# Modulated two-layer block: attention, expert feed-forward, second mixing and feed-forward

A Trainium2 kernel in raw Bass, and a series of changes to it. Each change is traced through the code, then its result is given.

The kernel programs the five engines directly inside one block, and semaphores order all work across engines and most of it within an engine. Attention walks 16 units (4 query chunks by 4 head groups): the tensor engine forms the products for the maxima, the scores and the weighted sums in PSUM banks, the scalar engine takes exponentials, the vector engine reduces, and the pool engine splits maxima and adds results into `x`. The sync engine loads query parts into four `qst` slots and stores the split maxima beside them. The expert feed-forward then loops over 4 chunks of 14 hidden tiles, with double-buffered `sig`, `tmul` and `hid` and one `yt` buffer that every chunk reuses. Later normalisations, the second mixing and a last feed-forward update the same `x` in SBUF.

## The inputs

The reference program's inputs, by name, type and shape:

~~~text
L0_attn_x: float32 [1, 2048, 256]
L0_attn_Wq: float32 [256, 256]
L0_attn_bq: float32 [256]
L0_attn_Wk: float32 [256, 256]
L0_attn_bk: float32 [256]
L0_attn_Wv: float32 [256, 256]
L0_attn_bv: float32 [256]
L0_ffn_router_w: float32 [8, 256]
L0_ffn_gate_w: float32 [8, 256, 176]
L0_ffn_up_w: float32 [8, 256, 176]
L0_ffn_down_w: float32 [8, 176, 256]
L0_ffn_s_gate_w: float32 [256, 352]
L0_ffn_s_gate_b: float32 [352]
L0_ffn_s_up_w: float32 [256, 352]
L0_ffn_s_up_b: float32 [352]
L0_ffn_s_down_w: float32 [352, 256]
L0_ffn_s_down_b: float32 [256]
L0_c: float32 [1, 256]
L0_wmod: float32 [256, 1536]
L1_attn_A_l: float32 [32, 32]
L1_attn_r_l: float32 [1]
L1_attn_B_l: float32 [32, 32]
L1_attn_C_l: float32 [32, 32]
L1_ffn_weight: float32 [256, 256]
L1_ffn_bias: float32 [256]
L1_c: float32 [1, 256]
L1_wmod: float32 [256, 1536]
~~~

## The kernel

This version passes the check below. Parts that the changes do not touch are left out, as marked.

~~~python
import struct
from contextlib import ExitStack
import concourse.bass as bass
import numpy as np
from concourse import mybir
F32 = mybir.dt.float32
BF16 = mybir.dt.bfloat16
ALU = mybir.AluOpType
ACT = mybir.ActivationFunctionType
AX = mybir.AxisListType
P = 128
T, D = 2048, 256
KT = D // P
NT = T // P
CH = 512
NC = T // CH
TPC = CH // P
H, DH = 16, 16
G = 4
NG = H // G
NU = NC * NG
MT = T // P
BLK = 6
KR = BLK * DH
NM = 3
Q_PART = (0, 0, 1, 0, 2, 1)
K_PART = (0, 1, 0, 2, 0, 1)
VW = 32
E, I, SI = 8, 176, 352
IE = E * I // P
IA = E * I + SI
NI = -(-IA // P)
LAST = IA - (NI - 1) * P
DX = 32
EPS = 1e-5
LEAD = 4
MI = G * TPC
def build(nc, x_in, wq, bq, wk, bk, wv, bv, routerT, gate_w, up_w, down_w, sg_w, sg_b, su_w, su_b,
# ... lines 39 to 42 left out
    def region(nbytes):
        at = top[0]
        top[0] += -(-nbytes // 32) * 32
        assert top[0] <= nc.sbuf_usable_end, top[0]
        return at
    def at(name, shape, dt, offset):
        return nc.alloc_sbuf_tensor_at(name, shape, dt, offset=offset)
    def new(name, shape, dt=F32):
        n = int(np.prod(shape[1:])) * (2 if dt == BF16 else 4)
        return at(name, shape, dt, region(n))
    with ctx:
# ... lines 54 to 59 left out
        GCA, GSA, GA, GB = range(4)
# ... lines 61 to 101 left out
        wq_sb = at("wq_sb", [P, KT, D], F32, v_reg + 30720)
        wg_sb = at("wg_sb", [P, KT, IA], F32, k_reg)
        wu_sb = at("wu_sb", [P, KT, IA], F32, k_reg + 16384)
        wd_sb = at("wd_sb", [P, NI, D], F32, k_reg + 32768)
        hid = at("hid", [P, 2, CH], F32, k_reg + 49152)
        sig = at("sig", [P, 2, CH], F32, k_reg + 49152 + 4096)
        tmul = at("tmul", [P, 2, CH], F32, k_reg + 49152 + 8192)
        yt = at("yt", [P, TPC, D], F32, k_reg + 49152 + 12288)
        sel = at("sel", [E, E * I], F32, qp_reg)
        ceT = at("ceT", [E, T], F32, qp_reg + 5632)
        lg = at("lg", [P, NT, E], F32, qp_reg + 13824)
        pr = at("pr", [P, NT, E], F32, qp_reg + 13824 + 512)
        rank = at("rank", [P, NT, E], F32, qp_reg + 13824 + 1024)
        r16 = at("r16", [P, NT], F32, qp_reg + 13824 + 1536)
# ... lines 116 to 120 left out
        RGA = 4
# ... lines 122 to 135 left out
        ps = ctx.enter_context(nc.psum_tensor("ps", [P, 8, CH], F32))
        names = {}
        def sem(name):
            names[name] = ctx.enter_context(nc.semaphore(name))
            return names[name]
# ... lines 141 to 172 left out
        kd = nc.dram_tensor("k_parts", (3, D, T), BF16, kind="Internal").ap()
        qd = nc.dram_tensor("q_parts", (3, D, T), BF16, kind="Internal").ap()
        x_v = x_in.rearrange("(t p) d -> p t d", p=P)
        out_v = out.rearrange("(t p) d -> p t d", p=P)
        def ln(n, c):
            return NC * n + c
        @block.sync
        def _(sp):
# ... lines 181 to 186 left out
            def store_parts(src, dst, ft, c, sem_):
                cols = slice(CH * c, CH * (c + 1))
                sp.dma_start(dst[:, P * ft:P * (ft + 1), cols].rearrange("a p n -> p a n"),
                             src[:, ft, :, cols]).then_inc(sem_, 16)
            def load_k(g, sem_):
                for b in range(BLK):
                    sp.dma_start(kst[DH * b:DH * (b + 1), G * g:G * (g + 1), :],
                                 kd[K_PART[b]].rearrange("(h d) n -> d h n", d=DH)[:, G * g:G * (g + 1), :]
                                 ).then_inc(sem_, 16)
            def load_q(g, c):
                for b in range(BLK):
                    sp.dma_start(qst[DH * b:DH * (b + 1), g, :, :],
                                 qd[Q_PART[b]].rearrange("(h d) n -> d h n", d=DH)[:, G * g:G * (g + 1), bass.ts(c, CH)]
                                 ).then_inc(q_in, 16)
            def store_max(slot):
                for m in range(NM):
                    sp.dma_start(qst[KR + m:KR + m + 1, slot, :, :].rearrange("p k (j n) -> p (k j) n", j=TPC),
                                 nmp[:, m, :]).then_inc(nm_in, 16)
            for c in range(NC):
                for ft in range(KT):
# ... lines 207 to 210 left out
            for c in range(NC):
# ... lines 212 to 214 left out
                if c == 0:
                    sp.wait_ge(qd_out, 16 * KT)
                    load_q(0, 0)
                    load_k(1, kst_in[1])
                    sp.wait_ge(q_in, 16 * BLK)
                    load_q(1, 0)
                    sp.wait_ge(q_in, 16 * BLK * 2)
            load_k(2, kst_in[2])
            load_k(3, kst_in[2])
            sp.wait_ge(qd_out, 16 * KT * NC)
            sp.wait_ge(nm_s, 1)
            store_max(0)
            sp.wait_ge(nm_in, 16 * NM)
            for v in range(2, G):
                load_q(v, 0)
                sp.wait_ge(q_in, 16 * BLK * (v + 1))
                sp.wait_ge(nm_s, v)
                store_max(v - 1)
                sp.wait_ge(nm_in, 16 * NM * v)
            for v in range(G, NU):
                c, g = v // NG, v % NG
                sp.wait_ge(sc_ps, G * MT * (v - NG + 1))
                load_q(g, c)
                sp.wait_ge(q_in, 16 * BLK * (v + 1))
                sp.wait_ge(nm_s, v)
                store_max((v - 1) % NG)
                sp.wait_ge(nm_in, 16 * NM * v)
            sp.wait_ge(nm_s, NU)
            store_max(NG - 1)
            sp.wait_ge(sc_ps, G * MT * (NU - 3))
            sp.dma_start(wg_sb[:, :, 0:E * I].rearrange("p k (e i) -> p k e i", e=E)[:, 0],
                         gate_w.rearrange("e (k p) i -> k p e i", p=P)[0]).then_inc(ffw_in[0], 16)
            sp.dma_start(wg_sb[:, :, 0:E * I].rearrange("p k (e i) -> p k e i", e=E)[:, 1],
                         gate_w.rearrange("e (k p) i -> k p e i", p=P)[1]).then_inc(ffw_in[0], 16)
            sp.dma_start(wg_sb[:, :, E * I:IA], sg_w.rearrange("(k p) i -> p k i", p=P)).then_inc(ffw_in[0], 16)
            sp.wait_ge(sc_ps, G * MT * (NU - 2))
            sp.dma_start(wu_sb[:, :, 0:E * I].rearrange("p k (e i) -> p k e i", e=E)[:, 0],
                         up_w.rearrange("e (k p) i -> k p e i", p=P)[0]).then_inc(ffw_in[1], 16)
            sp.dma_start(wu_sb[:, :, 0:E * I].rearrange("p k (e i) -> p k e i", e=E)[:, 1],
                         up_w.rearrange("e (k p) i -> k p e i", p=P)[1]).then_inc(ffw_in[1], 16)
            sp.dma_start(wu_sb[:, :, E * I:IA], su_w.rearrange("(k p) i -> p k i", p=P)).then_inc(ffw_in[1], 16)
            sp.wait_ge(sc_ps, G * MT * (NU - 1))
            sp.dma_start(wd_sb[:, 0:IE, :], down_w.rearrange("e i d -> (e i) d").rearrange("(t p) d -> p t d", p=P)
                         ).then_inc(ffw_in[2], 16)
            sp.dma_start(wd_sb[:, IE:NI - 1, :], sd_w[0:(NI - 1 - IE) * P, :].rearrange("(t p) d -> p t d", p=P)
                         ).then_inc(ffw_in[2], 16)
            sp.dma_start(wd_sb[0:LAST, NI - 1, :], sd_w[(NI - 1 - IE) * P:SI, :]).then_inc(ffw_in[2], 16)
            sp.wait_ge(pv_s, MT * NU)
            sp.dma_start(wmod_sb[:], wmod1.rearrange("(k p) n -> p k n", p=P)).then_inc(mod1_in, 16)
            sp.wait_ge(att_s, NU)
            sp.dma_start(sdb_row[:], sd_b.unsqueeze(0).to_broadcast([P, D])).then_inc(l1_in, 16)
            sp.dma_start(b1_row[:], b1.unsqueeze(0).to_broadcast([P, D])).then_inc(l1_in, 16)
# ... lines 267 to 272 left out
        def _(pe):
            def modulation(n):
                for j in range(12):
                    for k in range(KT):
                        last = nc.tensor.matmul(ps[:, 7, j:j + 1], wmod_sb[:, k, P * j:P * (j + 1)],
                                                c_sil[n][:, k:k + 1], start=k == 0, stop=k == KT - 1)
                last.then_inc(mcol_ps, 1)
                for j in range(3):
                    for k in range(KT):
                        last = nc.tensor.matmul(ps[:, 4 + j, :], cb[:, k, :], wmod_sb[:, k, CH * j:CH * (j + 1)],
                                                start=k == 0, stop=k == KT - 1)
                last.then_inc(mrow_ps, 1)
            def transposes(n, c):
                q = ln(n, c)
                pe.wait_ge(xh_s, TPC * (q + 1))
                pe.wait_ge(hT_s, KT * q)
                for ft in range(KT):
                    for j in range(TPC):
                        last = nc.tensor.transpose(ps[:, ft, P * j:P * (j + 1)],
                                                   xh[:, q % 2, j, P * ft:P * (ft + 1)], ident[:])
                    last.then_inc(tr_ps, 1)
            def project(i, w, c, ft):
                pe.wait_ge(hT_s, KT * (c + 1))
                if i >= 2:
                    pe.wait_ge(q32_s, i - 1)
                for k in range(KT):
                    last = nc.tensor.matmul(ps[:, 2 + i % 2, :], w[:, k, P * ft:P * (ft + 1)],
                                            hT[:, k, CH * c:CH * (c + 1)], start=k == 0, stop=k == KT - 1)
                last.then_inc(proj_ps, 1)
# ... lines 302 to 329 left out
            def maxima(g, i, p, n):
                if not isinstance(n, int) or n >= 2:
                    pe.wait_ge(mx_read, n - 1)
                hd, j = i // TPC, i % TPC
                for m in range(2):
                    col = CH * (2 * p + m)
                    last = nc.tensor.matmul(ps[:, 2 * p + m, :], qst[0:KR, g, hd, P * j:P * (j + 1)],
                                            kst[0:KR, G * g + hd, col:col + CH], start=True, stop=True)
                last.then_inc(mx_ps, 1)
            def max_row(v, n_pairs):
                pe.wait_ge(nmx_s, v + 1)
                pe.wait_ge(mx_read, n_pairs)
                nc.tensor.transpose(ps[0:MI, 2, 0:P], nmx[:], ident[:]).then_inc(nmT_ps, 1)
            def unit(u, g, ahead, first=False):
                pe.wait_ge(nm_in, (u + 1) * (16 * NM))
                for t in range(MT):
                    run = (t + LEAD < MI and ahead >= 1) or (t + LEAD >= MI and ahead >= 2)
                    nxt = t + LEAD < MI
                    i = (t + LEAD) % MI
                    v, vg = (u + 1, (g + 1) % NG) if nxt else (u + 2, (g + 2) % NG)
                    if run and i == 0:
                        pe.wait_ge(q_in, (u + 3) * (16 * BLK))
                    pairs = v * (2 * MI) + 2 * i
                    if run:
                        if t == 4 and not first:
                            pe.wait_ge(oT_s, u)
                        maxima(vg, i, 0, pairs)
                    for k in range(G):
                        if k == 0 and not (first and t == 0):
                            pe.wait_ge(p_s, u * (G * MT) + G * t)
                        if k == G - 1:
                            pe.wait_ge(p_s, u * (G * MT) + G * t + 1)
                        if k == 2 and run:
                            if t == 14:
                                pe.wait_ge(nmT_s, u + 2)
                            maxima(vg, i, 1, pairs + 1)
                        nc.tensor.matmul(ps[:, 4 + k % 3, :], kst[0:KR + NM, G * g + k, P * t:P * (t + 1)],
                                         qst[0:KR + NM, g, k, :], start=True, stop=True).then_inc(sc_ps, 1)
                    if t == 3 and not first:
                        pe.wait_ge(o_s, u)
                        if ahead >= 1:
                            pe.wait_ge(mx_read, pairs + 1)
                        for j in range(TPC):
                            last = nc.tensor.transpose(ps[:, 0, P * j:P * (j + 1)], o_sb[:, P * j:P * (j + 1)], ident[:])
                        last.then_inc(oT_ps, 1)
                    if t == 13 and ahead >= 1:
                        max_row(u + 1, (u + 2) * (2 * MI) + (4 if ahead >= 2 else 0))
                    if t == 0 and not first:
                        weigh((g - 1) % NG, MT - 1)
                    if t >= 1:
                        if t == 1 and not first:
                            pe.wait_ge(o_s, u)
                        weigh(g, t - 1)
            def weigh(g, t):
                for k in range(G):
                    last = nc.tensor.matmul(ps[VW * k:VW * (k + 1), 7, :], vp[:, t, G * g + k, :], prob[:, t % 2, k, :],
                                            start=t == 0, stop=t == MT - 1)
                last.then_inc(pv_s, 1)
            pe.wait_ge(kst_in[0], 16 * BLK)
            pe.wait_ge(q_in, 16 * BLK)
            pe.wait_ge(q32_s, 2 * KT * NC)
            for i in range(MI):
                for p in range(2):
                    maxima(0, i, p, 2 * i + p)
            max_row(0, 2 * MI)
            pe.wait_ge(kst_in[1], 16 * BLK)
            pe.wait_ge(q_in, 16 * BLK * 2)
            for i in range(LEAD):
                for p in range(2):
                    if i == 0 and p == 1:
                        pe.wait_ge(nmT_s, 1)
                    maxima(1, i, p, 2 * MI + 2 * i + p)
            pe.wait_ge(v_s, MT // 2)
            pe.wait_ge(vconst, 1)
            pe.wait_ge(kst_one, 1)
            pe.wait_ge(kst_in[2], 32 * BLK)
            unit(0, 0, 2, first=True)
            with pe.Fori(0, NC - 1) as c:
                for g in range(1, NG + 1):
                    unit(c * NG + g, g % NG, 2)
            for g in range(1, NG):
                unit(NU - NG + g, g, min(2, NG - 1 - g))
            pe.wait_ge(p_s, NU * G * MT)
            weigh(NG - 1, MT - 1)
            pe.wait_ge(o_s, NU)
            pe.wait_ge(oT_s, NU - 1)
            for j in range(TPC):
                last = nc.tensor.transpose(ps[:, 0, P * j:P * (j + 1)], o_sb[:, P * j:P * (j + 1)], ident[:])
            last.then_inc(oT_ps, 1)
            pe.wait_ge(mod1_in, 16)
            pe.wait_ge(cb_ready, 2)
            modulation(1)
            pe.wait_ge(oT_s, NU)
            for c in range(NC):
                transposes(1, c)
# ... lines 425 to 440 left out
                pe.wait_ge(ffw_in[n], count)
            pe.wait_ge(mrow_ready, 2)
            with pe.Fori(0, NC) as c:
                def down(it):
                    rows = P if it < NI - 1 else LAST
                    pe.wait_ge(hid_s, c * NI + it + 1)
                    if it == 0:
                        pe.wait_ge(y_read, c)
                    for j in range(TPC):
                        last = nc.tensor.matmul(ps[:, 6 + j // 2, D * (j % 2):D * (j % 2 + 1)],
                                                hid[0:rows, it % 2, P * j:P * (j + 1)], wd_sb[0:rows, it, :],
                                                start=it == 0 and j % 2 == 0, stop=it == NI - 1, skip_group_check=True)
                    last.then_inc(hid_used, 1)
                for it in range(NI):
                    rows = P if it < NI - 1 else LAST
                    pe.wait_ge(hid_s, c * NI + max(it - 1, 0))
                    for w, b in ((wg_sb, 0), (wu_sb, 2)):
                        for k in range(KT):
                            last = nc.tensor.matmul(ps[0:rows, b + it % 2, :], w[:, k, P * it:P * it + rows],
                                                    hT[:, k, bass.ts(c, CH)], start=k == 0, stop=k == KT - 1)
                    last.then_inc(gu_ps, 1)
                    if it < IE:
                        if it == 0:
                            pe.wait_ge(hid_s, c * NI)
                        nc.tensor.matmul(ps[:, 4 + it % 2, :], sel[:, P * it:P * (it + 1)], ceT[:, bass.ts(c, CH)],
                                         start=True, stop=True).then_inc(cb_ps, 1)
                    if it >= 1:
                        down(it - 1)
                down(NI - 1)
            pe.wait_ge(y_s, NT)
            pe.wait_ge(y_read, NC)
            transposes(2, 0)
            pe.wait_ge(ux_s, 1)
            for n, w in enumerate((BT_sb, CT_sb)):
                last = nc.tensor.matmul(ps[0:DX, 2, D * n:D * (n + 1)], w[:], ux[:], start=True, stop=True)
            last.then_inc(uw_ps, 1)
# ... lines 477 to 494 left out
                    last = nc.tensor.matmul(ps[:, 5 + t % 2, 0:D], hT[:, k, P * t:P * (t + 1)], att[:, k, :],
                                            start=k == 0, stop=k == KT - 1)
                last.then_inc(za_ps, 1)
                if t == 1:
                    pe.wait_ge(xa_s, 1)
                    nc.tensor.matmul(ps[0:DX, 7, 0:D], AT_sb[:], xa[:], start=True, stop=True).then_inc(axa_ps, 1)
            def feed(c):
                pe.wait_ge(hT_s, KT * (ln(3, c) + 1))
                for j in range(TPC):
                    t = TPC * c + j
                    if t >= 2:
                        pe.wait_ge(f_read, t - 1)
                    else:
                        pe.wait_ge(uw_s, 1)
                        pe.wait_ge(relu_s, 1)
                    for k in range(KT):
                        last = nc.tensor.matmul(ps[:, 2 + t % 2, 0:D], hT[:, k, P * t:P * (t + 1)], bwT[:, k, :],
                                                start=k == 0, stop=k == KT - 1)
                    last.then_inc(f_ps, 1)
            pe.wait_ge(bwT_s, 1)
            transposes(3, 0)
            for c in range(1, NC):
                transposes(3, c)
                feed(c - 1)
            feed(NC - 1)
        @block.scalar
        def _(act):
            act.dma_start(c_col[0][:], c0.rearrange("o (k p) -> p (o k)", p=P), allow_slow_non_contiguous=True).then_inc(mod_in, 16)
            act.dma_start(wmod_sb[:], wmod0.rearrange("(k p) n -> p k n", p=P)).then_inc(mod_in, 16)
            small = [(bk_col[:], bk.rearrange("(k p) -> p k", p=P)), (bq_col[:], bq.rearrange("(k p) -> p k", p=P)),
                     (c_col[1][:], c1.rearrange("o (k p) -> p (o k)", p=P)),
                     (rw[:], routerT.rearrange("(k p) e -> p k e", p=P)),
                     (AT_sb[:], AT), (BT_sb[:], BT), (CT_sb[:], CT), (r_col[:], r_l.unsqueeze(0).to_broadcast([P, 1]))]
            for dst, src in small:
                act.dma_start(dst, src, allow_slow_non_contiguous=True).then_inc(small_in, 16)
            act.wait_ge(bias0, 1)
            n_small = len(small)
            for b_sb, b in ((bg, sg_b), (bu, su_b)):
                act.dma_start(b_sb[:, IE:NI - 1], b[0:(NI - 1 - IE) * P].rearrange("(t p) -> p t", p=P),
                              allow_slow_non_contiguous=True).then_inc(small_in, 16)
                act.dma_start(b_sb[0:LAST, NI - 1:NI], b[(NI - 1 - IE) * P:SI].unsqueeze(1)).then_inc(small_in, 16)
            act.wait_ge(mod_in, 32)
            act.wait_ge(small_in, 16 * (n_small + 4))
            for n in range(2):
                last = nc.scalar.activation(c_sil[n][:], c_col[n][:], ACT.Silu)
            last.then_inc(c_ready, 1)
            act.wait_ge(consts, 1)
            def deviation(n, c):
                q = ln(n, c)
                act.wait_ge(var_s, TPC * (q + 1))
                act.wait_ge(rs_s, q)
                nc.scalar.activation(std[:], mvs[n][:, TPC * c:TPC * (c + 1), 1], ACT.Sqrt, bias=eps[:, 0:1]).then_inc(std_s, 1)
            def modulate(n, c):
                q = ln(n, c)
                first = 0 if n % 2 == 0 else 6
                for ft in range(KT):
                    act.wait_ge(tr_ps, KT * q + ft + 1)
                    nc.scalar.activation(hT[:, ft, CH * c:CH * (c + 1)], ps[:, ft, :], ACT.Identity,
                                         scale=mcol[n // 2][:, first + 2 + ft:first + 3 + ft],
                                         bias=mcol[n // 2][:, first + ft:first + 1 + ft]).then_inc(hT_s, 1)
            def proj(i, b_col, ft):
                act.wait_ge(proj_ps, i + 1)
                if i >= 2:
                    act.wait_ge(split_s, i - 1)
                nc.scalar.activation(q32[:, i % 2, :], ps[:, 2 + i % 2, :], ACT.Identity,
                                     bias=b_col[:, ft:ft + 1]).then_inc(q32_s, 1)
# ... lines 561 to 575 left out
            def max_rows(v):
                act.wait_ge(nmT_ps, v + 1)
                act.wait_ge(nm_s, v)
                nc.scalar.activation(nm32[:], ps[0:MI, 2, 0:P], ACT.Copy).then_inc(nmT_s, 1)
            def leave_output(u):
                act.wait_ge(pv_s, (u + 1) * MT)
                act.wait_ge(oT_ps, u)
                nc.scalar.activation(o_sb[:], ps[:, 7, :], ACT.Copy).then_inc(o_s, 1)
            def leave_transposed(u):
                act.wait_ge(oT_ps, u + 1)
                act.wait_ge(att_s, u)
                nc.scalar.activation(o_tm[:].rearrange("p j k w -> p (j k w)"), ps[:, 0, :], ACT.Copy).then_inc(oT_s, 1)
            def unit(u, first, ahead):
                for t in range(MT):
                    if t == 1 and not first:
                        leave_output(u - 1)
                    if t == 4 and not first:
                        leave_transposed(u - 1)
                    if t == 14 and ahead >= 1:
                        max_rows(u + 1)
                    for k in range(G):
                        act.wait_ge(sc_ps, u * (G * MT) + G * t + k + 1)
                        if k == 0 and not (first and t < 2):
                            act.wait_ge(pv_s, u * MT + t - 1)
                        nc.scalar.activation(prob[:, t % 2, k, :], ps[:, 4 + k % 3, :], ACT.Exp,
                                             scale=DH ** -0.5).then_inc(p_s, 1)
# ... lines 602 to 615 left out
            act.wait_ge(rt, 2)
            nc.scalar.activation(pr[:], lg[:], ACT.Exp).then_inc(exp_s, 1)
            with act.Fori(0, NC) as c:
                for it in range(NI):
                    rows = P if it < NI - 1 else LAST
                    act.wait_ge(gu_ps, c * NI + it + 1)
                    act.wait_ge(hid_s, c * NI + max(it - 1, 0))
                    nc.scalar.activation(sig[0:rows, it % 2, :], ps[0:rows, it % 2, :], ACT.Silu,
                                         bias=bg[0:rows, it:it + 1]).then_inc(sig_s, 1)
            for c in range(NC):
                deviation(2, c)
                modulate(2, c)
            act.wait_ge(s1_ps, 1)
            nc.scalar.activation(att[:].rearrange("p k m -> p (k m)"), ps[:, 3, :], ACT.Relu).then_inc(relu_s, 1)
            for c in range(NC):
                deviation(3, c)
                modulate(3, c)
        @block.vector
        def _(dve):
            steps = [0]
            def then(ins):
                steps[0] += 1
                ins.then_inc(rows_step, 1)
                dve.wait_ge(rows_step, steps[0])
            dve.wait_ge(small_in, 0)
            for b_sb in (bg, bu):
                last = nc.vector.memset(b_sb[:], 0.0)
            last.then_inc(bias0, 1)
            def statistics(n, c):
                q = ln(n, c)
                if q >= 1:
                    dve.wait_ge(var_s, TPC * q)
                for j in range(TPC):
                    nc.vector.bn_stats(bn_st[:, j, :], x[:, TPC * c + j, :]).then_inc(bn_s, 1)
                dve.wait_ge(bn_s, TPC * (q + 1))
                for j in range(TPC):
                    nc.vector.bn_aggr(mvs[n][:, TPC * c + j, :], bn_st[:, j, :]).then_inc(var_s, 1)
            def normalise(n, c):
                q = ln(n, c)
                dve.wait_ge(std_s, q + 1)
                nc.vector.reciprocal(rss[n][:, TPC * c:TPC * (c + 1)], std[:]).then_inc(rs_s, 1)
                dve.wait_ge(rs_s, q + 1)
                if q >= 2:
                    dve.wait_ge(tr_ps, KT * (q - 1))
                for j in range(TPC):
                    t = TPC * c + j
                    nc.vector.tensor_scalar(xh[:, q % 2, j, :], x[:, t, :], mvs[n][:, t, 0:1], rss[n][:, t:t + 1],
                                            ALU.subtract, ALU.mult).then_inc(xh_s, 1)
            def broadcast_c(n):
                for k in range(KT):
                    last = nc.vector.tensor_copy(cb[:, k, :], c_sil[n][:, k:k + 1].to_broadcast([P, P]))
                last.then_inc(cb_ready, 1)
            def columns(n):
                dve.wait_ge(mcol_ps, n + 1)
                then(nc.vector.tensor_copy(mcol[n][:], ps[:, 7, 0:12]))
                for a in (2, 8):
                    last = nc.vector.tensor_scalar(mcol[n][:, a:a + 2], mcol[n][:, a:a + 2], 1.0, None, ALU.add)
                last.then_inc(mcol_ready, 1)
            def gate_row(dst, src, tmp):
                then(nc.vector.tensor_scalar(tmp, src, 0.0, 2.0, ALU.is_ge, ALU.mult))
                then(nc.vector.scalar_tensor_tensor(dst, src, -1.0, src, ALU.mult, ALU.max))
                then(nc.vector.tensor_scalar(dst, dst, 0.25, None, ALU.max))
                then(nc.vector.scalar_tensor_tensor(dst, tmp, -1.0, dst, ALU.add, ALU.mult))
            def modulation_rows(n, rows):
                dve.wait_ge(mrow_ps, n + 1)
                for j in range(3):
                    ins = nc.vector.tensor_copy(mrow[:, 2 * j:2 * j + 2, :].rearrange("p a d -> p (a d)"), ps[:, 4 + j, :])
                    if j < 2:
                        ins
                then(ins)
                gate_row(rows[:, GA, :], mrow[:, 2, :], rows[:, GCA, :])
                gate_row(rows[:, GB, :], mrow[:, 5, :], rows[:, GCA, :])
                then(nc.vector.scalar_tensor_tensor(rows[:, GCA, :], mrow[:, 1, :], 1.0, rows[:, GA, :], ALU.add, ALU.mult))
                then(nc.vector.tensor_tensor(rows[:, GSA, :], mrow[:, 0, :], rows[:, GA, :], ALU.mult))
            def split(i, parts, ft, c):
                b, cols = i % 2, slice(CH * c, CH * (c + 1))
                dve.wait_ge(q32_s, i + 1)
                nc.vector.tensor_copy(parts[:, ft, 0, cols], q32[:, b, :]).then_inc(hi_s, 1)
                dve.wait_ge(hi_s, i + 1)
                nc.vector.tensor_tensor(res[:, b, :], q32[:, b, :], parts[:, ft, 0, cols], ALU.subtract).then_inc(r_s, 1)
                dve.wait_ge(r_s, i + 1)
                nc.vector.tensor_copy(parts[:, ft, 1, cols], res[:, b, :]).then_inc(mid_s, 1)
                dve.wait_ge(mid_s, i + 1)
                nc.vector.tensor_tensor(parts[:, ft, 2, cols], res[:, b, :], parts[:, ft, 1, cols],
                                        ALU.subtract).then_inc(split_s, 1)
# ... lines 701 to 725 left out
            for i in range(MT // 2):
                dve.wait_ge(v_ps, i + 1)
                nc.vector.tensor_tensor(vp[:, 2 * i:2 * i + 2, :, 0:DH],
                                        ps[:, 4 + i % 2, :].rearrange("p (j h d) -> p j h d", j=2, h=H),
                                        bv_row[:].rearrange("p (h d) -> p h d", h=H).unsqueeze(1).to_broadcast([P, 2, H, DH]),
                                        ALU.add).then_inc(v_s, 1)
            def reduce_pair(i, p, n):
                dve.wait_ge(mx_ps, n + 1)
                nc.vector.tensor_reduce(mxp[:, i, p:p + 1], ps[:, 2 * p:2 * p + 2, :], AX.XY, ALU.max).then_inc(mx_read, 1)
            def negative_max(v):
                dve.wait_ge(mx_read, (v + 1) * (2 * MI))
                dve.wait_ge(nmT_ps, v)
                nc.vector.tensor_reduce(nmx[:], mxp[:], AX.X, ALU.max, negate=True).then_inc(nmx_s, 1)
            def invert_sums(u):
                dve.wait_ge(oT_s, u + 1)
                dve.wait_ge(att_s, u)
                nc.vector.reciprocal(rec[:], o_tm[:, :, :, DH]).then_inc(rec_s, 1)
            def unit(u, first, ahead):
                for t in range(MT):
                    i = (t + LEAD) % MI
                    v = u + 1 if t + LEAD < MI else u + 2
                    run = (t + LEAD < MI and ahead >= 1) or (t + LEAD >= MI and ahead >= 2)
                    if run:
                        for p in range(2):
                            if i == 0 and p == 0:
                                dve.wait_ge(nmx_s, v)
                            reduce_pair(i, p, v * (2 * MI) + 2 * i + p)
                    if t + LEAD == MI - 1 and ahead >= 1:
                        negative_max(u + 1)
                    if t == 5 and not first:
                        invert_sums(u - 1)
# ... lines 757 to 769 left out
            invert_sums(NU - 1)
            dve.wait_ge(pv_s, MT * NU)
            broadcast_c(1)
            dve.wait_ge(att_s, NU)
            columns(1)
            modulation_rows(1, rows1)
# ... lines 776 to 784 left out
            rt_n = [0]
            def rt_then(ins):
                rt_n[0] += 1
                ins.then_inc(rt, 1)
                dve.wait_ge(rt, rt_n[0])
            rt_then(nc.vector.tensor_copy(lg[:], ps[:, 2, 0:NT * E].rearrange("p (t e) -> p t e", e=E)))
# ... lines 791 to 804 left out
            rt_then(nc.vector.tensor_reduce(r16[:], lg[:], AX.X, ALU.add))
            rt_then(nc.vector.reciprocal(r16b[:], r16[:]))
            nc.vector.tensor_tensor(lg[:], lg[:], r16b[:].unsqueeze(2).to_broadcast([P, NT, E]), ALU.mult).then_inc(ce_s, 1)
            for c in range(NC):
                dve.wait_ge(ce_ps, c + 1)
                nc.vector.tensor_copy(ceT[:, CH * c:CH * (c + 1)], ps[0:E, c % 2, :]).then_inc(ceT_s, 1)
            with dve.Fori(0, NC) as c:
                for it in range(NI):
                    rows = P if it < NI - 1 else LAST
                    dve.wait_ge(sig_s, c * NI + it + 1)
                    up, sg, hd = ps[0:rows, 2 + it % 2, :], sig[0:rows, it % 2, :], hid[0:rows, it % 2, :]
                    if it < IE:
                        dve.wait_ge(hid_s, c * NI + max(it - 1, 0))
                        nc.vector.scalar_tensor_tensor(tmul[:, it % 2, :], up, bu[:, it:it + 1], sg, ALU.add, ALU.mult).then_inc(t_s, 1)
                        dve.wait_ge(t_s, c * IE + it + 1)
                        dve.wait_ge(cb_ps, c * IE + it + 1)
                        dve.wait_ge(hid_used, c * NI + max(it - 1, 0))
                        nc.vector.tensor_tensor(hd, ps[:, 4 + it % 2, :], tmul[:, it % 2, :], ALU.mult).then_inc(hid_s, 1)
                    else:
                        dve.wait_ge(hid_used, c * NI + it - 1)
                        nc.vector.scalar_tensor_tensor(hd, up, bu[0:rows, it:it + 1], sg, ALU.add, ALU.mult).then_inc(hid_s, 1)
                dve.wait_ge(hid_used, (c + 1) * NI)
                dve.wait_ge(y_s, c * TPC)
                gb = rows0[:, GB, :].unsqueeze(1).to_broadcast([P, TPC, D])
                nc.vector.tensor_tensor(yt[:], ps[:, 6:8, :].rearrange("p b (j d) -> p (b j) d", j=2), gb,
                                        ALU.mult).then_inc(y_read, 1)
            for c in range(NC):
                dve.wait_ge(y_s, TPC * (c + 1))
                statistics(2, c)
                if c >= 2:
                    dve.wait_ge(res1_s, TPC * (c - 1))
                normalise(2, c)
                if c == 0:
                    dve.wait_ge(xh_s, TPC * (ln(2, 0) + 1))
                    then(nc.vector.scalar_tensor_tensor(ux[:], mrow[0:DX, 1, :], 1.0, xh[0:DX, 0, 0, :], ALU.add, ALU.mult))
                    nc.vector.tensor_tensor(ux[:], ux[:], mrow[0:DX, 0, :], ALU.add).then_inc(ux_s, 1)
            dve.wait_ge(uw_ps, 1)
            nc.vector.tensor_copy(uu[:], ps[0:DX, 2, 0:D])
# ... lines 843 to 849 left out
            then(nc.vector.tensor_tensor(bw[:], bw[:], w1_sb[:], ALU.subtract))
            nc.vector.tensor_tensor(bw[:], bw[:], w1_sb[:], ALU.add).then_inc(bw_s, 1)
            dve.wait_ge(bwT_ps, 1)
            nc.vector.tensor_copy(bwT[:].rearrange("p k o -> p (k o)"), ps[:, 4, :]).then_inc(bwT_s, 1)
            dve.wait_ge(res1_s, NT)
            for t in range(NT):
                b = ps[:, 5 + t % 2, 0:D]
                dve.wait_ge(za_ps, t + 1)
                if t >= 2:
                    dve.wait_ge(za_s, t - 1)
                if t == 0:
                    nc.vector.tensor_copy(xa[:], b[0:DX]).then_inc(xa_s, 1)
# ... lines 862 to 864 left out
                    nc.vector.tensor_tensor(yt2[0:DX, 0, :], ps[0:DX, 7, 0:D], rows1[0:DX, GA, :], ALU.mult).then_inc(axa_s, 1)
                    dve.wait_ge(axa_s, 1)
                else:
                    nc.vector.tensor_tensor(yt2[:, t % 2, :], b, rows1[:, RGA, :], ALU.mult).then_inc(za_read, 1)
                dve.wait_ge(za_read, t + 1)
                nc.vector.tensor_tensor(x[:, t, :], x[:, t, :], yt2[:, t % 2, :], ALU.add).then_inc(za_s, 1)
            def add_feed(c):
                for t in range(TPC * c, TPC * (c + 1)):
                    dve.wait_ge(xb_s, t + 1)
                    dve.wait_ge(f_ps, t + 1)
                    if t >= 2:
                        dve.wait_ge(f_s, t - 1)
                    nc.vector.tensor_tensor(yt2[:, t % 2, :], ps[:, 2 + t % 2, 0:D], rows1[:, GB, :], ALU.mult).then_inc(f_read, 1)
                    dve.wait_ge(f_read, t + 1)
                    nc.vector.tensor_tensor(x[:, t, :], x[:, t, :], yt2[:, t % 2, :], ALU.add).then_inc(f_s, 1)
            for c in range(NC):
                dve.wait_ge(za_s, TPC * (c + 1))
                statistics(3, c)
                normalise(3, c)
                if c >= 1:
                    add_feed(c - 1)
            add_feed(NC - 1)
        @block.gpsimd
        def _(pool):
            setup = [0]
            def then(ins):
                setup[0] += 1
                ins.then_inc(res_step, 1)
                pool.wait_ge(res_step, setup[0])
            nc.gpsimd.memset(eps[:], EPS)
# ... lines 895 to 898 left out
            one_pair = struct.unpack("<f", struct.pack("<I", 0x3F803F80))[0]
            nc.gpsimd.memset(kst[KR:KR + NM].rearrange("p h t -> p (h t)").bitcast(F32), one_pair).then_inc(kst_one, 1)
            pool.wait_ge(kst_one, 1)
            pool.wait_ge(proj_ps, 2 * KT * NC)
            pool.wait_ge(mrow_ready, 1)
            nc.gpsimd.memset(vp[:, :, :, DH + 1:VW], 0.0)
            nc.gpsimd.memset(vp[:, :, :, DH], 1.0).then_inc(vconst, 1)
            pool.wait_ge(vconst, 1)
            def split_max(v):
                pool.wait_ge(nmT_s, v + 1)
                pool.wait_ge(nm_in, v * (16 * NM))
                nc.gpsimd.tensor_copy(nmp[:, 0, :], nm32[:]).then_inc(nm_step, 1)
                pool.wait_ge(nm_step, v * 3 + 1)
                nc.gpsimd.tensor_tensor(nmr[:], nm32[:], nmp[:, 0, :], ALU.subtract).then_inc(nm_step, 1)
                pool.wait_ge(nm_step, v * 3 + 2)
                nc.gpsimd.tensor_copy(nmp[:, 1, :], nmr[:]).then_inc(nm_step, 1)
                pool.wait_ge(nm_step, v * 3 + 3)
                nc.gpsimd.tensor_tensor(nmp[:, 2, :], nmr[:], nmp[:, 1, :], ALU.subtract).then_inc(nm_s, 1)
            def residual(lo, hi):
                for t in range(lo, hi):
                    then(nc.gpsimd.tensor_scalar(xt[:], x[:, t, :], mvs[0][:, t, 0:1], rss[0][:, t:t + 1],
                                                 ALU.subtract, ALU.mult))
                    then(nc.gpsimd.tensor_tensor(xt[:], xt[:], rows0[:, GCA, :], ALU.mult))
                    then(nc.gpsimd.tensor_tensor(xt[:], xt[:], rows0[:, GSA, :], ALU.add))
                    then(nc.gpsimd.tensor_tensor(x[:, t, :], x[:, t, :], xt[:], ALU.add))
            def add_attention(u, c, g):
# ... lines 925 to 933 left out
                dst = x[:, c * TPC:(c + 1) * TPC, w * g:w * (g + 1)]
                nc.gpsimd.tensor_tensor(dst, dst, flat, ALU.add).then_inc(att_s, 1)
            split_max(0)
            pool.wait_ge(nm_s, 1)
            pool.wait_ge(split_s, KT * NC)
            pool.wait_ge(kd_out, 16 * KT * NC)
            residual(0, NT // 2)
            split_max(1)
            pool.wait_ge(nm_s, 2)
            residual(NT // 2, NT)
            for u in range(NU):
                add_attention(u, u // NG, u % NG)
                pool.wait_ge(att_s, u + 1)
                if u + 2 < NU:
                    split_max(u + 2)
                    pool.wait_ge(nm_s, u + 3)
            pool.wait_ge(qd_out, 16 * KT * NC)
            then(nc.gpsimd.memset(tri[:], 1.0))
# ... lines 952 to 955 left out
                                    channel_multiplier=I).then_inc(sel_s, 1)
            pool.wait_ge(mrow_ready, 2)
            pool.wait_ge(xh_s, TPC * ln(2, 0))
            for t in range(NT):
                nc.gpsimd.tensor_tensor(x[:, t, :], x[:, t, :], gsd[:], ALU.add).then_inc(xsd_s, 1)
            pool.wait_ge(xsd_s, NT)
            for c in range(NC):
                pool.wait_ge(y_read, c + 1)
                for j in range(TPC):
                    t = TPC * c + j
                    nc.gpsimd.tensor_tensor(x[:, t, :], x[:, t, :], yt[:, j, :], ALU.add).then_inc(y_s, 1)
            n0 = 0
            for t in range(NT):
                q = ln(2, 0) * TPC + t
                pool.wait_ge(xh_s, q + 1)
                if t >= 1:
                    pool.wait_ge(res1_s, t)
                xh_t = xh[:, (t // TPC) % 2, t % TPC, :]
                nc.gpsimd.tensor_tensor(xt[:], xh_t, rows1[:, GCA, :], ALU.mult).then_inc(res1_step, 1)
                pool.wait_ge(res1_step, 2 * t + 1)
                nc.gpsimd.tensor_tensor(xt[:], xt[:], rows1[:, GSA, :], ALU.add).then_inc(res1_step, 1)
                pool.wait_ge(res1_step, 2 * t + 2)
                nc.gpsimd.tensor_tensor(x[:, t, :], x[:, t, :], xt[:], ALU.add).then_inc(res1_s, 1)
                if t == TPC - 1:
                    pool.wait_ge(relu_s, 1) if False else None
            pool.wait_ge(relu_s, 1)
            nc.gpsimd.affine_select(att[:, KT - 1, :], att[:, KT - 1, :], [[1, D]], ALU.not_equal, 0.0,
                                    base=-((P - 1) * D + D - 1), channel_multiplier=D).then_inc(att_z, 1)
            for t in range(NT):
                pool.wait_ge(xh_s, TPC * ln(3, 0) + t + 1)
                nc.gpsimd.tensor_tensor(x[:, t, :], x[:, t, :], gb1[:], ALU.add).then_inc(xb_s, 1)
    return nc
def kernel(L0_attn_x, L0_attn_Wq, L0_attn_bq, L0_attn_Wk, L0_attn_bk, L0_attn_Wv, L0_attn_bv, L0_ffn_router_w,
# ... lines 989 to 1003 left out
    for name, a in laid:
        arrays[name] = np.ascontiguousarray(a)
        args.append(nc.dram_tensor(name, arrays[name].shape, F32, kind="ExternalInput").ap())
    args.append(nc.dram_tensor("out", (T, D), F32, kind="ExternalOutput").ap())
# ... lines 1008 to 1011 left out
~~~

## The check

Each version is built for the chip and then run in the instruction-level simulator with its race detector on. The run must end, and the outputs must be finite and agree with the reference within bounds. A version can fail by a data race (a PSUM bank conflict among them), a semaphore race, a deadlock, NaN or inf, wrong values, a read of memory that it has not written, or a refusal by the build. The simulator fills memory that was never written with NaN and refuses most reads of bytes that still belong to an earlier tile.

## Change 1, to the kernel above

~~~diff
--- before.py
+++ after.py
@@ -105,8 +105,8 @@
         wd_sb = at("wd_sb", [P, NI, D], F32, k_reg + 32768)
         hid = at("hid", [P, 2, CH], F32, k_reg + 49152)
         sig = at("sig", [P, 2, CH], F32, k_reg + 49152 + 4096)
-        tmul = at("tmul", [P, 2, CH], F32, k_reg + 49152 + 8192)
-        yt = at("yt", [P, TPC, D], F32, k_reg + 49152 + 12288)
+        tmul = at("tmul", [P, CH], F32, k_reg + 49152 + 8192)
+        yt = at("yt", [P, TPC, D], F32, k_reg + 49152 + 10240)
         sel = at("sel", [E, E * I], F32, qp_reg)
         ceT = at("ceT", [E, T], F32, qp_reg + 5632)
         lg = at("lg", [P, NT, E], F32, qp_reg + 13824)
@@ -231,14 +231,18 @@
                 sp.wait_ge(nm_s, v)
                 store_max(v - 1)
                 sp.wait_ge(nm_in, 16 * NM * v)
-            for v in range(G, NU):
-                c, g = v // NG, v % NG
-                sp.wait_ge(sc_ps, G * MT * (v - NG + 1))
-                load_q(g, c)
-                sp.wait_ge(q_in, 16 * BLK * (v + 1))
-                sp.wait_ge(nm_s, v)
-                store_max((v - 1) % NG)
-                sp.wait_ge(nm_in, 16 * NM * v)
+            with sp.Fori(1, NC) as c:
+                read = [sp.snap(c * (NG * G * MT) + G * MT * (g - NG + 1)) for g in range(NG)]
+                loaded = [sp.snap(c * (16 * BLK * NG) + 16 * BLK * (g + 1)) for g in range(NG)]
+                split = [sp.snap(c * NG + g) for g in range(NG)]
+                stored = [sp.snap(c * (16 * NM * NG) + 16 * NM * g) for g in range(NG)]
+                for g in range(NG):
+                    sp.wait_ge(sc_ps, read[g])
+                    load_q(g, c)
+                    sp.wait_ge(q_in, loaded[g])
+                    sp.wait_ge(nm_s, split[g])
+                    store_max((g - 1) % NG)
+                    sp.wait_ge(nm_in, stored[g])
             sp.wait_ge(nm_s, NU)
             store_max(NG - 1)
             sp.wait_ge(sc_ps, G * MT * (NU - 3))
@@ -498,7 +502,10 @@
                 if t == 1:
                     pe.wait_ge(xa_s, 1)
                     nc.tensor.matmul(ps[0:DX, 7, 0:D], AT_sb[:], xa[:], start=True, stop=True).then_inc(axa_ps, 1)
-            def feed(c):
+            for c in range(NC):
+                transposes(3, c)
+                if c == 0:
+                    pe.wait_ge(bwT_s, 1)
                 pe.wait_ge(hT_s, KT * (ln(3, c) + 1))
                 for j in range(TPC):
                     t = TPC * c + j
@@ -511,12 +518,6 @@
                         last = nc.tensor.matmul(ps[:, 2 + t % 2, 0:D], hT[:, k, P * t:P * (t + 1)], bwT[:, k, :],
                                                 start=k == 0, stop=k == KT - 1)
                     last.then_inc(f_ps, 1)
-            pe.wait_ge(bwT_s, 1)
-            transposes(3, 0)
-            for c in range(1, NC):
-                transposes(3, c)
-                feed(c - 1)
-            feed(NC - 1)
         @block.scalar
         def _(act):
             act.dma_start(c_col[0][:], c0.rearrange("o (k p) -> p (o k)", p=P), allow_slow_non_contiguous=True).then_inc(mod_in, 16)
@@ -814,12 +815,11 @@
                     dve.wait_ge(sig_s, c * NI + it + 1)
                     up, sg, hd = ps[0:rows, 2 + it % 2, :], sig[0:rows, it % 2, :], hid[0:rows, it % 2, :]
                     if it < IE:
-                        dve.wait_ge(hid_s, c * NI + max(it - 1, 0))
-                        nc.vector.scalar_tensor_tensor(tmul[:, it % 2, :], up, bu[:, it:it + 1], sg, ALU.add, ALU.mult).then_inc(t_s, 1)
+                        nc.vector.scalar_tensor_tensor(tmul[:], up, bu[:, it:it + 1], sg, ALU.add, ALU.mult).then_inc(t_s, 1)
                         dve.wait_ge(t_s, c * IE + it + 1)
                         dve.wait_ge(cb_ps, c * IE + it + 1)
                         dve.wait_ge(hid_used, c * NI + max(it - 1, 0))
-                        nc.vector.tensor_tensor(hd, ps[:, 4 + it % 2, :], tmul[:, it % 2, :], ALU.mult).then_inc(hid_s, 1)
+                        nc.vector.tensor_tensor(hd, ps[:, 4 + it % 2, :], tmul[:], ALU.mult).then_inc(hid_s, 1)
                     else:
                         dve.wait_ge(hid_used, c * NI + it - 1)
                         nc.vector.scalar_tensor_tensor(hd, up, bu[0:rows, it:it + 1], sg, ALU.add, ALU.mult).then_inc(hid_s, 1)
@@ -868,8 +868,13 @@
                     nc.vector.tensor_tensor(yt2[:, t % 2, :], b, rows1[:, RGA, :], ALU.mult).then_inc(za_read, 1)
                 dve.wait_ge(za_read, t + 1)
                 nc.vector.tensor_tensor(x[:, t, :], x[:, t, :], yt2[:, t % 2, :], ALU.add).then_inc(za_s, 1)
-            def add_feed(c):
-                for t in range(TPC * c, TPC * (c + 1)):
+            for c in range(NC):
+                dve.wait_ge(za_s, TPC * (c + 1))
+                statistics(3, c)
+                normalise(3, c)
+            for c in range(NC):
+                for j in range(TPC):
+                    t = TPC * c + j
                     dve.wait_ge(xb_s, t + 1)
                     dve.wait_ge(f_ps, t + 1)
                     if t >= 2:
@@ -877,13 +882,6 @@
                     nc.vector.tensor_tensor(yt2[:, t % 2, :], ps[:, 2 + t % 2, 0:D], rows1[:, GB, :], ALU.mult).then_inc(f_read, 1)
                     dve.wait_ge(f_read, t + 1)
                     nc.vector.tensor_tensor(x[:, t, :], x[:, t, :], yt2[:, t % 2, :], ALU.add).then_inc(f_s, 1)
-            for c in range(NC):
-                dve.wait_ge(za_s, TPC * (c + 1))
-                statistics(3, c)
-                normalise(3, c)
-                if c >= 1:
-                    add_feed(c - 1)
-            add_feed(NC - 1)
         @block.gpsimd
         def _(pool):
             setup = [0]
~~~

The change single-buffers `tmul` and moves `yt`, rolls the sync engine's `v` loop into a `Fori`, and issues each final feed right after its own transposes while the vector engine normalises every chunk first. Two things are to be checked: whether the waits on `f_read` in the feed and on `tr_ps` in `normalise(3, c)` can all be met, and whether each `tmul` write follows its last read.

In the feed at `t == 2` the tensor engine waits for `f_read` at 1, and `transposes(3, 1)` stands behind that wait. The vector engine increments `f_read` only after `normalise(3, 3)`, where `q` is 15 and `dve.wait_ge(tr_ps, KT * (q - 1))` asks for 28, the count that `transposes(3, 1)` completes. Each waits for the other, which is a circle. Both engines reach it only after their feed-forward `Fori`, so what happens there comes first.

In that loop `tmul` is now one buffer. At `it == 0` of chunk 0 the `tensor_tensor` into `hd` reads it and raises `hid_s` to 1. At `it == 1` the `scalar_tensor_tensor` overwrites it behind `sig_s` at 2. The activation behind that count waited for `hid_s` at `c * NI + max(it - 1, 0)`, which is 0, and so did the matmuls counted by `gu_ps`.

The vector engine's last wait on itself is `t_s` at 1, the instruction before the read. The Trainium skill's VectorE page calls the flush between instructions no data-visibility fence, so the write of `tmul` races with that read.

Verdict: it fails with a data race.

Result: the version failed with a data race.

~~~text
RaceCondition: Single-core race (core 0)
WRITE(tmul_110) without proper synchronization with prior op READ(tmul_110) which is DVE instruction #783, but this WRITE is only synchronized with DVE instructions through #782.
Prior Instruction I-5689 : DVE TensorTensor wait:S[hid_used]>=R[DVE_tmp_5676] out=[dt.float32@hid_108_set:[[1024, 128], [1, 512]]] in=[dt.float32@ps_set+2048:[[4096, 128], [1, 512]], dt.float32@tmul_110_set:[[512, 128], [1, 512]]] op=AluOpType.mult  update:S[hid_s]++1
[cut]
~~~

## Change 2, to the kernel above

~~~diff
--- before.py
+++ after.py
@@ -231,14 +231,18 @@
                 sp.wait_ge(nm_s, v)
                 store_max(v - 1)
                 sp.wait_ge(nm_in, 16 * NM * v)
-            for v in range(G, NU):
-                c, g = v // NG, v % NG
-                sp.wait_ge(sc_ps, G * MT * (v - NG + 1))
-                load_q(g, c)
-                sp.wait_ge(q_in, 16 * BLK * (v + 1))
-                sp.wait_ge(nm_s, v)
-                store_max((v - 1) % NG)
-                sp.wait_ge(nm_in, 16 * NM * v)
+            with sp.Fori(1, NC) as c:
+                read = [sp.snap(c * (NG * G * MT) + G * MT * (g - NG + 1)) for g in range(NG)]
+                loaded = [sp.snap(c * (16 * BLK * NG) + 16 * BLK * (g + 1)) for g in range(NG)]
+                split = [sp.snap(c * NG + g) for g in range(NG)]
+                stored = [sp.snap(c * (16 * NM * NG) + 16 * NM * g) for g in range(NG)]
+                for g in range(NG):
+                    sp.wait_ge(sc_ps, read[g])
+                    load_q(g, c)
+                    sp.wait_ge(q_in, loaded[g])
+                    sp.wait_ge(nm_s, split[g])
+                    store_max((g - 1) % NG)
+                    sp.wait_ge(nm_in, stored[g])
             sp.wait_ge(nm_s, NU)
             store_max(NG - 1)
             sp.wait_ge(sc_ps, G * MT * (NU - 3))
@@ -824,12 +828,14 @@
                         dve.wait_ge(hid_used, c * NI + it - 1)
                         nc.vector.scalar_tensor_tensor(hd, up, bu[0:rows, it:it + 1], sg, ALU.add, ALU.mult).then_inc(hid_s, 1)
                 dve.wait_ge(hid_used, (c + 1) * NI)
-                dve.wait_ge(y_s, c * TPC)
                 gb = rows0[:, GB, :].unsqueeze(1).to_broadcast([P, TPC, D])
                 nc.vector.tensor_tensor(yt[:], ps[:, 6:8, :].rearrange("p b (j d) -> p (b j) d", j=2), gb,
                                         ALU.mult).then_inc(y_read, 1)
-            for c in range(NC):
-                dve.wait_ge(y_s, TPC * (c + 1))
+                dve.wait_ge(y_read, c + 1)
+                x_c = x[:, bass.ds(c * TPC, TPC), :]
+                nc.vector.tensor_tensor(x_c, x_c, yt[:], ALU.add).then_inc(y_s, 1)
+            for c in range(NC):
+                dve.wait_ge(y_s, c + 1)
                 statistics(2, c)
                 if c >= 2:
                     dve.wait_ge(res1_s, TPC * (c - 1))
~~~

The change rolls the sync engine's `v` loop into a `Fori` with snapped thresholds and has the vector engine add `yt` into `x` and increment `y_s`. Two things are to be checked: whether `read`, `loaded`, `split` and `stored` equal the unrolled thresholds for every `v`, and whether each chunk of `yt` enters `x` exactly once, after the `gsd` adds, with `y_s` counting only those adds.

With `v = c * NG + g`, the old `G * MT * (v - NG + 1)` is `c * 256 + 64 * (g - 3)`, which is `read[g]`: 64 at `v` 4 and 768 at `v` 15. `loaded[g]` is `c * 384 + 96 * (g + 1)`, so 480 and 1536, equal to `16 * BLK * (v + 1)`. `split[g]` is `v`. `stored[g]` is `c * 192 + 48 * g`, so 192 and 720, equal to `48 * v`. The slot `(g - 1) % NG` equals `(v - 1) % NG`. The rolled loop keeps every threshold.

The vector engine now adds `yt` into `x_c` after `y_read` reaches `c + 1`. The pool engine's loop waits for that same count and adds `yt[:, j, :]` into `x[:, t, :]` as well, so `y_s` collects 4 + 16 increments and each chunk is added twice. At count 1 both engines update `x[:, 0, :]` with no wait between them: the vector read races with the pool's `yt` write. The `gsd` adds are a second fault, since `y_read` counts only vector work; the pool's `yt` add follows them behind `pool.wait_ge(xsd_s, NT)` and is the later write that the read meets.

Verdict: it fails with a data race.

Result: the version failed with a data race.

~~~text
RaceCondition: Single-core race (core 0)
READ(x_49) without proper synchronization with prior op WRITE(x_49) which is Pool instruction #209, but this READ is only synchronized with Pool instructions through #192.
Prior Instruction I-6635 :  PL TensorTensor wait:S[y_read]>=1 out=[dt.float32@x_49_set:[[4096, 128], [1, 256]]] in=[dt.float32@x_49_set:[[4096, 128], [1, 256]], dt.float32@yt_111_set:[[1024, 128], [1, 256]]] op=AluOpType.add  update:S[y_s]++1
Current Instruction I-5823 : DVE TensorTensor out=[dt.float32@x_49_set:R[DVE_tmp_5830][[4096, 128], [1, 1024]]] in=[dt.float32@x_49_set:R[DVE_tmp_5830][[4096, 128], [1, 1024]], dt.float32@yt_111_set:[[1024, 128], [1, 1024]]] op=AluOpType.add  update:S[y_s]++1
~~~

## Change 3, to the kernel above

~~~diff
--- before.py
+++ after.py
@@ -231,14 +231,18 @@
                 sp.wait_ge(nm_s, v)
                 store_max(v - 1)
                 sp.wait_ge(nm_in, 16 * NM * v)
-            for v in range(G, NU):
-                c, g = v // NG, v % NG
-                sp.wait_ge(sc_ps, G * MT * (v - NG + 1))
-                load_q(g, c)
-                sp.wait_ge(q_in, 16 * BLK * (v + 1))
-                sp.wait_ge(nm_s, v)
-                store_max((v - 1) % NG)
-                sp.wait_ge(nm_in, 16 * NM * v)
+            with sp.Fori(1, NC) as c:
+                read = [sp.snap(c * (NG * G * MT) + G * MT * (g - NG + 1)) for g in range(NG)]
+                loaded = [sp.snap(c * (16 * BLK * NG) + 16 * BLK * (g + 1)) for g in range(NG)]
+                split = [sp.snap(c * NG + g) for g in range(NG)]
+                stored = [sp.snap(c * (16 * NM * NG) + 16 * NM * g) for g in range(NG)]
+                for g in range(NG):
+                    sp.wait_ge(sc_ps, read[g])
+                    load_q(g, c)
+                    sp.wait_ge(q_in, loaded[g])
+                    sp.wait_ge(nm_s, split[g])
+                    store_max((g - 1) % NG)
+                    sp.wait_ge(nm_in, stored[g])
             sp.wait_ge(nm_s, NU)
             store_max(NG - 1)
             sp.wait_ge(sc_ps, G * MT * (NU - 3))
@@ -637,7 +641,6 @@
                 steps[0] += 1
                 ins.then_inc(rows_step, 1)
                 dve.wait_ge(rows_step, steps[0])
-            dve.wait_ge(small_in, 0)
             for b_sb in (bg, bu):
                 last = nc.vector.memset(b_sb[:], 0.0)
             last.then_inc(bias0, 1)
@@ -680,8 +683,6 @@
                 dve.wait_ge(mrow_ps, n + 1)
                 for j in range(3):
                     ins = nc.vector.tensor_copy(mrow[:, 2 * j:2 * j + 2, :].rearrange("p a d -> p (a d)"), ps[:, 4 + j, :])
-                    if j < 2:
-                        ins
                 then(ins)
                 gate_row(rows[:, GA, :], mrow[:, 2, :], rows[:, GCA, :])
                 gate_row(rows[:, GB, :], mrow[:, 5, :], rows[:, GCA, :])
~~~

The change rolls the sync engine's `v` loop into a `Fori` over `c` with snapped thresholds, and deletes a `small_in` wait for zero and a bare `ins` expression. Two things are to be checked: whether `read`, `loaded`, `split` and `stored` equal the unrolled thresholds for every `c` and `g`, and whether the memsets of `bg` and `bu` stay ordered before the DMAs into them.

The old loop ran `v` from 4 to 15; the new one runs `c` from 1 to 3 and `g` from 0 to 3, so `v = c * NG + g`. `read[g]` is `c * 256 + 64 * (g - 3)`, which is `64 * (v - 3)`: 64 at the first trip and 768 at the last. `loaded[g]` is `c * 384 + 96 * (g + 1)`, which is `96 * (v + 1)`: 480 and 1536. `split[g]` is `v`, and `stored[g]` is `c * 192 + 48 * g`, which is `48 * v`: 192 and 720. The store slot `(g - 1) % NG` equals `(v - 1) % NG`, and `load_q` already addresses its chunk with `bass.ts(c, CH)`.

A wait for `small_in` at 0 is met by a semaphore that has not moved, so it ordered nothing. The memset of `bu` carries `bias0`, and the memset of `bg` is ahead of it in the VectorE queue, which the Trainium skill's PSUM page calls strict FIFO. The scalar engine passes `act.wait_ge(bias0, 1)` before it issues the DMAs into `bg` and `bu`. The bare `ins` emits no instruction. All orders stand.

Verdict: it passes the check.

Result: the version passed the check.
